# Windowed attention gated by routed expert outputs, with residual input

A Trainium2 kernel in raw Bass, and a series of changes to it. Each change is traced through the code, then its result is given.

The kernel normalises each sequence, routes rows to experts, sorts them into 128-row tiles, and runs the expert products in groups of four tiles before the attention phase. Attention works in units of eight heads: a step on unit `u` multiplies exponentials and values for `u`, finds row maxima for unit `u + 1` and projects unit `u + 2`, while the sync engine moves query and key parts through `parts_dram` into `q_stack` and `k_stack`. Two stacks alternate by `c`, and one PSUM tensor `ps` of eight banks is shared by both phases. Every engine runs its own instruction stream, and semaphores counted by hand order the engines and the DMAs. Float32 operands of `product` are split into a high and a low part, and each such product sums three of the four partial products.

## The inputs

The reference program's inputs, by name, type and shape:

~~~text
L0_attn_x: float32 [16, 512, 256]
L0_attn_w_in: float32 [768, 256]
L0_attn_b_in: float32 [768]
L0_attn_w_out: float32 [256, 256]
L0_attn_b_out: float32 [256]
L0_ffn_gate_w: float32 [8, 256]
L0_ffn_w_gate: float32 [8, 128, 256]
L0_ffn_w_up: float32 [8, 128, 256]
L0_ffn_w_down: float32 [8, 256, 128]
~~~

## The kernel

This version passes the check below. Parts that the changes do not touch are left out, as marked.

~~~python
from contextlib import ExitStack
import concourse.bass as bass
from concourse import mybir
ALU = mybir.AluOpType
ACT = mybir.ActivationFunctionType
F32 = mybir.dt.float32
F32R = mybir.dt.float32r
BF16 = mybir.dt.bfloat16
I32 = mybir.dt.int32
U32 = mybir.dt.uint32
AX_X = mybir.AxisListType.X
P = 128
NEG = -1e30
EPS = 1e-5
PRODUCTS = ((0, 0), (0, 1), (1, 0))
def build(nc, x, w_qkv_t, b_in, w_out_t, b_out, gate_t, w_gate_t, w_up_t, w_down_t, out):
    SEQS, T, D = x.shape
    E, _, I = w_gate_t.shape
    HEADS = 16
    HD = D // HEADS
    N = SEQS * T
    TILES = N // P
    QT = T // P
    DC = D // P
    UNIT_HEADS = HEADS // 2
    PAIRS = UNIT_HEADS // 2
    SCALE = 1.0 / HD ** 0.5
    FT = TILES + E
    FG = FT // 4
    ROWS = FT * P
    assert (T, D, I, HD, QT, FT % 4) == (512, 256, 128, 16, 4, 0)
    x_g = x.rearrange("s (t p) d -> s p t d", p=P)
    out_g = out.rearrange("s (t p) d -> s p t d", p=P)
    xn_dram = nc.dram_tensor("xn_scratch", [SEQS, P, QT, D], F32).ap()
    sorted_dram = nc.dram_tensor("sorted_scratch", [ROWS, D], F32).ap()
    y_dram = nc.dram_tensor("expert_out_scratch", [ROWS, D], F32).ap()
    parts_dram = nc.dram_tensor("parts_scratch", [2, 6, P, T], F32).ap()
    with ExitStack() as ctx:
        def sb(name, shape, dt=F32):
            return ctx.enter_context(nc.sbuf_tensor(name, shape, dt))
        ident = sb("ident", [P, P])
        upper_b = sb("upper_b", [P, P], BF16)
        ones_b = sb("ones_b", [P, P], BF16)
        mask = sb("mask", [P, 3, P])
        ones64 = sb("ones64", [P, TILES])
        eps_t = sb("eps_t", [P, 1])
        b_qk = sb("b_qk", [P, 4])
        b_v = sb("b_v", [P, D])
        b_o = sb("b_o", [P, D])
# ... lines 50 to 85 left out
        KEY_ROWS = slice(0, 6 * HD)
        MAX_ROWS = slice(6 * HD, 6 * HD + 2)
# ... lines 88 to 105 left out
        hid_t = sb("hid_t", [P, 2, 4 * P], F32R)
        ctx_t = hid_t[:, :, 0:DC * P].rearrange("p a (c t) -> p a c t", c=DC)
        tanh_y = raw[:, 0:2].rearrange("p a n -> p (a n)").rearrange("p (t d) -> p t d", t=4)
        ps = ctx.enter_context(nc.psum_tensor("ps", [P, 8, T], F32))
        names = """small_loaded weights_loaded weights_split consts_pool x_loaded0 x_loaded1 bn_done stats_done sd_done
            rstd_done xn_done xn_stored0 xn_stored1 rows_turned rows_hi rows_lo logits_done logits_copied logits_turned logits_kept routed route_link
            tanh_done onehot_ready counts_done positions_ready xn_again0 xn_again1 scaled padded pos_copied scattered0
            scattered1 experts_in0 experts_in1 experts_turned experts_hi experts_lo gu_done tanh_g_done act_g_done hid_done hid_turned
            hid_hi hid_lo y_done tanh_y_done y_ready y_stored0 y_stored1 next_loaded next_turned next_hi next_lo proj_done
            parts_hi parts_lo parts_written v_done v_staged v_copied stack_ready0 stack_ready1 s_done s_maxed max_hi
            max_lo max_turned max_evacuated m_ready0 m_ready1 st_done ex_done masked pv_done raw_done
            raw_turned recip_done ctx_done ctx_turned ctx_hi ctx_lo o_done sum_done gated_done residual_loaded
            residual_ready y_gathered out_ready out_stored ones_ready waits_passed""".split()
        sem = {name: ctx.enter_context(nc.semaphore(name)) for name in names}
        def carried(eng):
            eng.sem_inc(sem["waits_passed"], 1)
        def later(i, n):
            return not isinstance(i, int) or i >= n
        def product(dst, lhs, rhs, chunks, mm):
            todo = [(c, a, b) for c in range(chunks) for a, b in PRODUCTS]
            for n, (c, a, b) in enumerate(todo):
                last = mm(dst, lhs(a, c), rhs(b, c), start=(n == 0), stop=(n == len(todo) - 1))
            return last
        class Step:
            def __init__(self, i, c):
# ... lines 131 to 141 left out
        OUTPUT_JOBS = [
# ... lines 143 to 145 left out
        none = (None, None)
        def attention(eng, step):
            for i in (-1, 0, 1):
                for c in range(2):
                    step(i, c, Step(i, c))
            with eng.Fori(2, SEQS - 2) as i:
                for c in range(2):
                    step(i, c, Step(i, c))
            for i in range(SEQS - 2, SEQS + 1):
                for c in range(2):
                    step(i, c, Step(i, c))
        def key_span(tile):
            lo, hi = max(0, tile - 1), min(QT - 1, tile + 1)
            return lo, hi - lo + 1
        def store_parts(eng, c):
            for n in range(3):
                eng.dma_start(parts_dram[c, 2 * n:2 * n + 2].rearrange("b r t -> r b t"), parts[:, n:n + 2]).then_inc(
                    sem["parts_written"], 16)
        block = ctx.enter_context(nc.Block())
        @block.sync
        def _(sp):
            sp.dma_start(stage_gate, gate_t.rearrange("(c p) e -> p c e", p=P)).then_inc(sem["weights_loaded"], 16)
            sp.dma_start(x_in[:, 0], x_g[0]).then_inc(sem["x_loaded0"], 16)
            sp.dma_start(stage_qkv, w_qkv_t.rearrange("(c p) n -> p c n", p=P)).then_inc(sem["weights_loaded"], 16)
            sp.dma_start(stage_o, w_out_t.rearrange("(c p) n -> p c n", p=P)).then_inc(sem["weights_loaded"], 16)
            for n in range(4):
                sp.dma_start(b_qk[:, n:n + 1], b_in[n * P:(n + 1) * P].rearrange("(p o) -> p o", o=1)).then_inc(
                    sem["small_loaded"], 16)
            sp.dma_start(b_v[:], b_in[2 * D:3 * D].partition_broadcast(P)).then_inc(sem["small_loaded"], 16)
            sp.dma_start(b_o[:], b_out.partition_broadcast(P)).then_inc(sem["small_loaded"], 16)
            def load_rows(i, b, first=False):
                if not first:
                    sp.wait_ge(sem["xn_done"], i - 1)
                    carried(sp)
                sp.dma_start(x_in[:, b], x_g[i]).then_inc(sem[f"x_loaded{b}"], 16)
            def store_rows(i, b):
                sp.wait_ge(sem["xn_done"], i + 1)
                carried(sp)
                sp.dma_start(xn_dram[i], xn[:, b]).then_inc(sem[f"xn_stored{b}"], 16)
# ... lines 185 to 199 left out
            sp.dma_start(dn, w_down_t.rearrange("e i n -> i e n")).then_inc(sem["weights_loaded"], 16)
            sp.wait_ge(sem["xn_stored0"], 8 * SEQS)
            sp.wait_ge(sem["xn_stored1"], 8 * SEQS)
            sp.wait_ge(sem["rows_turned"], SEQS)
            sp.dma_start(xn[:, 0], xn_dram[0]).then_inc(sem["xn_again0"], 16)
            sp.dma_start(xn[:, 1], xn_dram[1]).then_inc(sem["xn_again1"], 16)
            sp.dma_start(x_next[:], xn_dram[0]).then_inc(sem["next_loaded"], 16)
            with sp.Fori(1, SEQS // 2) as pair:
                for b in range(2):
                    sp.wait_ge(sem["scaled"], 2 * pair + b - 1)
                    carried(sp)
                    sp.dma_start(xn[:, b], xn_dram[2 * pair + b]).then_inc(sem[f"xn_again{b}"], 16)
            sp.wait_ge(sem["scattered0"], 8 * TILES)
            sp.wait_ge(sem["scattered1"], 8 * TILES)
            sp.wait_ge(sem["padded"], 16 * E)
            xs_dram = sorted_dram.rearrange("(k t p) d -> k p t d", p=P, t=4)
            ys_dram = y_dram.rearrange("(k t p) d -> k p t d", p=P, t=4)
            def experts_load(k, b, first=False):
                if not first:
                    sp.wait_ge(sem["experts_turned"], k - 1)
                    carried(sp)
                sp.dma_start(xs[b], xs_dram[k]).then_inc(sem[f"experts_in{b}"], 16)
            def experts_store(k, b):
                sp.wait_ge(sem["y_ready"], k + 1)
                carried(sp)
                sp.dma_start(ys_dram[k], y_out[b]).then_inc(sem[f"y_stored{b}"], 16)
            experts_load(0, 0, first=True)
            experts_load(1, 1, first=True)
            for k in range(2, 5):
                experts_load(k, k % 2)
            with sp.Fori(0, FG // 2 - 3) as pair:
                for b in range(2):
                    experts_store(2 * pair + b, b)
                    experts_load(2 * pair + b + 5, 1 - b)
            experts_store(FG - 6, 0)
            experts_load(FG - 1, 1)
            for k in range(FG - 5, FG):
                experts_store(k, k % 2)
            def store_maxima(u, g, c):
                sp.wait_ge(sem["max_evacuated"], 2 * u + g + 1)
                carried(sp)
                for h in range(4):
                    stacked = PAIRS * (h % 2) + 2 * g + h // 2
                    sp.dma_start(q_stack[c][MAX_ROWS, stacked, :].bitcast(F32), max_t[2 * h:2 * h + 2, :]).then_inc(
                        sem[f"m_ready{g}"], 16)
            def load_stack(u, g, c):
                src = parts_dram[c].rearrange("b (j d p) t -> j b d (p t)", j=2, d=HD)[:, :, :, 2 * g * T:2 * (g + 1) * T]
                for j in range(2):
                    rows, h = slice(3 * HD * j, 3 * HD * (j + 1)), PAIRS * j + 2 * g
                    for n, dst in enumerate((q_stack[c][rows, h:h + 2, :], k_stack[c][rows, 2 * g:2 * g + 2, :])):
                        sp.dma_start(dst.rearrange("r p t -> r (p t)").bitcast(F32), src[j][3 * n:3 * n + 3]).then_inc(
                            sem[f"stack_ready{g}"], 16)
            sp.wait_ge(sem["parts_written"], 96)
            load_stack(0, 0, 0)
            load_stack(0, 1, 0)
            def step(i, c, has):
                u = has.u
                if has.load_next:
                    sp.wait_ge(sem["next_turned"], 2 * (i + 2))
                    carried(sp)
                    sp.dma_start(x_next[:], xn_dram[i + 2]).then_inc(sem["next_loaded"], 16)
                if isinstance(i, int) and i == -1 and c == 0:
                    for g in range(2):
                        sp.wait_ge(sem[f"stack_ready{g}"], 64)
                        load_stack(1, g, 1)
                if has.maxima_end:
                    store_maxima(u, 1, c)
                if has.project:
                    sp.wait_ge(sem["parts_lo"], 2 * (u + 2) + 2)
                    carried(sp)
                    store_parts(sp, c)
                    sp.wait_ge(sem["parts_written"], 48 * (u + 3))
                    carried(sp)
                    sp.wait_ge(sem["st_done"], 32 * u + 16)
                    carried(sp)
                    sp.wait_ge(sem["stack_ready0"], 64 * (u + 2))
                    carried(sp)
                    load_stack(u + 2, 0, c)
                if has.maxima:
                    store_maxima(u + 1, 0, 1 - c)
                if has.project:
                    sp.wait_ge(sem["st_done"], 32 * u + 32)
                    carried(sp)
                    sp.wait_ge(sem["stack_ready1"], 64 * (u + 2))
                    carried(sp)
                    load_stack(u + 2, 1, c)
                if c == 1 and has.output:
                    sp.wait_ge(sem["out_ready"], 4 * i)
                    carried(sp)
                    sp.dma_start(out_g[i - 1], gated).then_inc(sem["out_stored"], 16)
                if c == 1 and has.probs:
                    if isinstance(i, int) and i == 0:
                        sp.wait_ge(sem["y_stored0"], 8 * FG)
                        sp.wait_ge(sem["y_stored1"], 8 * FG)
                    sp.dma_start(xn[:, 0], xn_dram[i]).then_inc(sem["residual_loaded"], 16)
                    sp.dma_start(x_in[:, 0], x_g[i]).then_inc(sem["residual_loaded"], 16)
            attention(sp, step)
            sp.wait_ge(sem["out_stored"], 16 * SEQS)
        @block.gpsimd
        def _(pool):
# ... lines 300 to 319 left out
            g.iota(small[:, 0], pattern=[[P, E]], base=0, channel_multiplier=1,
                   allow_small_or_imprecise_dtypes=True).then_inc(sem["consts_pool"], 1)
            def rows_at(ap):
                return bass.IndirectOffsetOnAxis(ap=ap, axis=0)
            pool.wait_ge(sem["positions_ready"], 1)
            for n in range(E):
                g.indirect_dma_start(out=sorted_dram[:, :], out_offset=rows_at(pad_position[:, n:n + 1]),
                                     in_=zero_rows, in_offset=None).then_inc(sem["padded"], 16)
            def scatter(i, b, first=False):
                if not first:
# ... lines 330 to 336 left out
                for t in range(4):
                    g.indirect_dma_start(out=sorted_dram[:, :], out_offset=rows_at(pos4[:, b, t:t + 1]),
                                         in_=x_in[:, b, t, :], in_offset=None).then_inc(sem[f"scattered{b}"], 16)
            scatter(0, 0, first=True)
            scatter(1, 1, first=True)
            with pool.Fori(1, SEQS // 2) as pair:
                scatter(2 * pair, 0)
                scatter(2 * pair + 1, 1)
            pool.wait_ge(sem["gu_done"], FG)
            for c in range(2):
                last = g.memset(k_stack[c][P - 32:P].bitcast(F32), 1.0)
            last.then_inc(sem["ones_ready"], 1)
            pool.wait_ge(sem["ones_ready"], 1)
            pool.wait_ge(sem["small_loaded"], 96)
            pool.wait_ge(sem["y_stored0"], 8 * FG)
            pool.wait_ge(sem["y_stored1"], 8 * FG)
            def step(i, c, has):
                u = has.u
                for n in range(8):
                    if has.probs:
                        item = n % 4
                        lo, span = key_span(item)
                        pool.wait_ge(sem["ex_done"], 32 * u + 4 * n + 4)
                        carried(pool)
                        if item > 0:
                            v = probs[:, item, :, 0:P]
                            last = g.affine_select(out=v, in_=v, compare_op=ALU.is_ge, fill=0.0, base=0,
                                                   pattern=[[0, 4], [1, P]], channel_multiplier=-1)
                        if item < QT - 1:
                            v = probs[:, item, :, (span - 1) * P:span * P]
                            last = g.affine_select(out=v, in_=v, compare_op=ALU.is_ge, fill=0.0, base=0,
                                                   pattern=[[0, 4], [-1, P]], channel_multiplier=1)
                        last.then_inc(sem["masked"], 1)
                    if n == 1 and has.maxima:
                        if c == 1 or not later(i, 0):
                            pool.wait_ge(sem["v_staged"], 2 * (i + 2))
                            carried(pool)
                        if later(u if isinstance(i, int) else i, 1):
                            pool.wait_ge(sem["pv_done"], 8 * u)
                            carried(pool)
                        half = (1 - c) * UNIT_HEADS
                        g.tensor_copy(v_aug[1 - c][:, :, :, 0:HD],
                                      v_stage[:, :, half:half + UNIT_HEADS, :]).then_inc(sem["v_copied"], 1)
                    if c == 0 and n in (2, 3, 4, 5) and has.output:
                        if n == 2:
                            pool.wait_ge(sem["residual_loaded"], 32 * i)
                            carried(pool)
                        g.tensor_tensor(xn[:, 0, n - 2], xn[:, 0, n - 2], b_o[:], ALU.add).then_inc(
                            sem["residual_ready"], 1)
                    kind, t = OUTPUT_JOBS[c].get(n - 1, none) if n else ((OUTPUT_JOBS[0][7]) if c else none)
                    if kind == "out" and has.output:
                        pool.wait_ge(sem["gated_done"], 4 * (i - 1) + t + 1)
                        carried(pool)
                        g.tensor_tensor(gated[:, t], gated[:, t], x_in[:, 0, t], ALU.add).then_inc(sem["out_ready"], 1)
                    if c == 1 and n >= 6 and has.probs:
                        if n == 6:
                            if later(i, 1):
                                pool.wait_ge(sem["y_gathered"], 64 * i)
                                carried(pool)
                            g.tensor_copy(pos4[:, 0], position[:, bass.ds(i * 4, 4)]).then_inc(sem["pos_copied"], 1)
                            pool.wait_ge(sem["pos_copied"], SEQS + i + 1)
                            carried(pool)
                            if later(i, 1):
                                pool.wait_ge(sem["gated_done"], 4 * i)
                                carried(pool)
                        for t in (0, 1) if n == 6 else (2, 3):
                            g.indirect_dma_start(out=y_in[:, t, :], out_offset=None, in_=y_dram[:, :],
                                                 in_offset=rows_at(pos4[:, 0, t:t + 1])).then_inc(sem["y_gathered"], 16)
            attention(pool, step)
        @block.scalar
        def _(act):
            a = nc.scalar
            def deviation(i, b):
                act.wait_ge(sem["stats_done"], i + 1)
                a.activation(sd[:, b, :], mv[:, b, :, 1], ACT.Sqrt, bias=eps_t[:]).then_inc(sem["sd_done"], 1)
            def rows_hi(i, b, first=False):
                act.wait_ge(sem["rows_turned"], i + 1)
                if not first:
                    act.wait_ge(sem["logits_done"], i - 1)
                a.activation(xt[b][:, 0], ps[:, 2 * b:2 * b + 2, :], ACT.Copy).then_inc(sem["rows_hi"], 1)
            def copy_logits(i, b, first=False):
                act.wait_ge(sem["logits_done"], i + 1)
                if not first:
                    act.wait_ge(sem["logits_turned"], i - 1)
                a.activation(logits_t[0:E, b], ps[0:E, 4 + b, :], ACT.Copy).then_inc(sem["logits_copied"], 1)
# ... lines 422 to 437 left out
                rows_hi(2 * pair, 0)
            copy_logits(SEQS - 2, 0)
            rows_hi(SEQS - 1, 1)
            copy_logits(SEQS - 1, 1)
            act.wait_ge(sem["routed"], 1)
            a.activation(weight[:], top[:], ACT.Tanh, scale=0.5).then_inc(sem["tanh_done"], 1)
            def next_hi(job, ch):
                act.wait_ge(sem["next_turned"], job + 1)
                a.activation(xt[0][:, 0, ch], ps[:, 7, :], ACT.Copy).then_inc(sem["next_hi"], 1)
            def part_hi(w, c, n, first=False):
                act.wait_ge(sem["proj_done"], 2 * w + n + 1)
                if n == 0 and not first:
                    act.wait_ge(sem["parts_written"], 48 * w)
                col = 2 * n + c
                a.activation(parts[:, 1 + n].bitcast(F32R), ps[:, 7, :], ACT.Identity,
                             bias=b_qk[:, col:col + 1]).then_inc(sem["parts_hi"], 1)
            act.wait_ge(sem["small_loaded"], 96)
            next_hi(0, 0)
            next_hi(1, 1)
            for w in range(2):
                part_hi(w, w, 0, first=(w == 0))
                part_hi(w, w, 1)
                act.wait_ge(sem["parts_lo"], 2 * w + 2)
                store_parts(act, w)
            act.wait_ge(sem["parts_written"], 96)
            def two_banks(b):
                return ps[:, b:b + 2, :].rearrange("p b (t n) -> p (b t) n", t=2)
            def experts_hi(k, b, first=False):
                act.wait_ge(sem["experts_turned"], k + 1)
                if not first:
                    act.wait_ge(sem["gu_done"], k - 1)
                a.activation(xt[b][:, 0], ps[:, 0:2, :], ACT.Copy).then_inc(sem["experts_hi"], 1)
            def gate_tanh(k, first=False):
                act.wait_ge(sem["gu_done"], k + 1)
                if not first:
                    act.wait_ge(sem["hid_done"], k)
                a.activation(tanh_g, two_banks(2)[:, :, 0:I], ACT.Tanh, scale=0.5).then_inc(sem["tanh_g_done"], 1)
            def hid_hi(k, first=False):
                act.wait_ge(sem["hid_turned"], k + 1)
                if not first:
                    act.wait_ge(sem["y_done"], k)
                a.activation(hid_t[:, 0], ps[:, 4, :], ACT.Copy).then_inc(sem["hid_hi"], 1)
            def result_tanh(k, first=False):
                act.wait_ge(sem["y_done"], k + 1)
                if not first:
                    act.wait_ge(sem["y_ready"], k)
                a.activation(tanh_y, two_banks(5), ACT.Tanh, scale=0.5).then_inc(sem["tanh_y_done"], 1)
            experts_hi(0, 0, first=True)
# ... lines 486 to 505 left out
            def step(i, c, has):
                u = has.u
                def exp(n, h):
                    lo, span = key_span(n % 4)
                    e = 4 * n + h
                    act.wait_ge(sem["st_done"], 32 * u + e + 1)
                    if h == 0 and (not isinstance(i, int) or 8 * u + n - 3 > 0):
                        act.wait_ge(sem["pv_done"], 8 * u + n - 3)
                    a.activation(probs[:, n % 4, h, 0:span * P], ps[:, 4 + e % 2, 0:span * P], ACT.Exp,
                                 scale=SCALE).then_inc(sem["ex_done"], 1)
                for n in range(8):
                    if has.probs:
                        exp(n, 0)
                        exp(n, 1)
                    if has.project and n == 0:
                        part_hi(u + 2, c, 0)
                    if has.project and n == 2:
                        part_hi(u + 2, c, 1)
                    if has.turn and n in (3, 5):
                        next_hi(2 * (i + 2) + n // 5, n // 5)
                    if has.probs:
                        exp(n, 2)
                        exp(n, 3)
                    if n == 0 and has.probs_end or n == 4 and has.probs:
                        act.wait_ge(sem["pv_done"], 8 * u + n)
                        if n == 4 and c == 0 and later(i, 1):
                            act.wait_ge(sem["raw_turned"], 4 * i)
                        a.activation(raw[:, (2 * c + n // 4 - 1) % 4], ps[:, 6, :], ACT.Copy).then_inc(
                            sem["raw_done"], 1)
                    kind, t = OUTPUT_JOBS[c].get(n, none)
                    if kind == "back" and has.output:
                        act.wait_ge(sem["ctx_turned"], 4 * (i - 1) + t + 1)
                        a.activation(ctx_t[:, 0], ps[:, 3, 0:DC * P].rearrange("p (c t) -> p c t", c=DC),
                                     ACT.Copy).then_inc(sem["ctx_hi"], 1)
            attention(act, step)
        @block.vector
        def _(dve):
            v = nc.vector
            links = [0]
            def link(ins):
                links[0] += 1
                ins.then_inc(sem["route_link"], 1)
                dve.wait_ge(sem["route_link"], links[0])
            v.memset(ones64[:], 1.0)
            v.memset(zero_rows, 0.0)
            for c in range(2):
                v.memset(v_aug[c][:], 1.0)
            def split(dst, src):
                link(v.tensor_copy(dst(0), src))
                return v.tensor_tensor(dst(1), src, dst(0).bitcast(F32), ALU.subtract)
            dve.wait_ge(sem["weights_loaded"], 48)
            split(lambda h: w_gl[:, h], stage_gate).then_inc(sem["weights_split"], 1)
            split(lambda h: w_qkv[:, h], stage_qkv).then_inc(sem["weights_split"], 1)
            split(lambda h: w_o[:, h], stage_o).then_inc(sem["weights_split"], 1)
            def statistics(i, b):
                dve.wait_ge(sem[f"x_loaded{b}"], 8 * (i - b) + 16)
# ... lines 562 to 581 left out
            def rows_lo(i, b):
                dve.wait_ge(sem["rows_hi"], i + 1)
                v.tensor_tensor(xt[b][:, 1], ps[:, 2 * b:2 * b + 2, :], xt[b][:, 0].bitcast(F32),
                                ALU.subtract).then_inc(sem["rows_lo"], 1)
            def keep_logits(i, b):
                dve.wait_ge(sem["logits_turned"], i + 1)
                v.tensor_copy(logits[:, bass.ds(i * QT, QT), :],
                              ps[:, 6 + b, 0:QT * E].rearrange("p (t e) -> p t e", t=QT)).then_inc(sem["logits_kept"], 1)
# ... lines 590 to 678 left out
            dve.wait_ge(sem["weights_loaded"], 16 * 8)
            split(lambda h: w_gu[:, h], stage[:, 0:E * DC * 2 * I]).then_inc(sem["weights_split"], 1)
            split(lambda h: w_dn[:, h], stage[:, E * DC * 2 * I:]).then_inc(sem["weights_split"], 1)
            def next_lo(job, ch):
                dve.wait_ge(sem["next_hi"], job + 1)
                v.tensor_tensor(xt[0][:, 1, ch], ps[:, 7, :], xt[0][:, 0, ch].bitcast(F32), ALU.subtract).then_inc(
                    sem["next_lo"], 1)
# ... lines 686 to 718 left out
            def two_banks(b):
                return ps[:, b:b + 2, :].rearrange("p b (t n) -> p (b t) n", t=2)
            def experts_lo(k, b):
                dve.wait_ge(sem["experts_hi"], k + 1)
                v.tensor_tensor(xt[b][:, 1], ps[:, 0:2, :], xt[b][:, 0].bitcast(F32), ALU.subtract).then_inc(
                    sem["experts_lo"], 1)
            def hid_lo(k):
                dve.wait_ge(sem["hid_hi"], k + 1)
                v.tensor_tensor(hid_t[:, 1], ps[:, 4, :], hid_t[:, 0].bitcast(F32), ALU.subtract).then_inc(sem["hid_lo"], 1)
            def gate(k, first=False):
# ... lines 729 to 734 left out
                v.scalar_tensor_tensor(out=hid, in0=act_g, scalar=0.5, in1=two_banks(2)[:, :, I:2 * I], op0=ALU.mult,
                                       op1=ALU.mult).then_inc(sem["hid_done"], 1)
            def result(k, b, first=False):
                dve.wait_ge(sem["tanh_y_done"], k + 1)
                if not first:
                    dve.wait_ge(sem[f"y_stored{b}"], 8 * (k - b))
                v.scalar_tensor_tensor(out=y_out[b], in0=tanh_y, scalar=1.0, in1=two_banks(5), op0=ALU.add,
                                       op1=ALU.mult).then_inc(sem["y_ready"], 1)
            experts_lo(0, 0)
            experts_lo(1, 1)
# ... lines 745 to 765 left out
            def step(i, c, has):
# ... lines 767 to 776 left out
                def evacuate_maxima(w, g):
                    m = 2 * w + g
                    dve.wait_ge(sem["max_turned"], m + 1)
                    if not isinstance(m, int) or m > 0:
                        dve.wait_ge(sem[f"m_ready{1 - g}"], 64 * (w + g))
                    v.tensor_copy(max_t[:], ps[0:8, 7, :]).then_inc(sem["max_evacuated"], 1)
                def row_max(n):
                    head, tile = n // 4, n % 4
# ... lines 785 to 788 left out
                    v.tensor_tensor_reduce(out=ps[:, n % 3, 0:span * P], in0=ps[:, n % 3, 0:span * P],
                                           in1=mask[:, first:first + span].rearrange("p b k -> p (b k)"),
                                           scale=-1.0, scalar=-NEG, op0=ALU.add, op1=ALU.min,
                                           accum_out=neg_max[:, head // 4, tile, head % 4:head % 4 + 1]).then_inc(
                        sem["s_maxed"], 1)
                for n in range(8):
# ... lines 795 to 818 left out
                    if kind == "turn" and has.output:
                        view = ps[:, 3, :].rearrange("p (h d) -> p h d", d=32)
                        dve.wait_ge(sem["raw_turned"], done + 1)
                        v.reciprocal(recip[:], view[:, :, HD]).then_inc(sem["recip_done"], 1)
                        dve.wait_ge(sem["recip_done"], done + 1)
                        if t == 0 and later(i, 2):
                            dve.wait_ge(sem["ctx_turned"], done)
                        v.tensor_tensor(ctx_n[:, t], view[:, :, 0:HD],
                                        recip[:].unsqueeze(2).to_broadcast([P, HEADS, HD]), ALU.mult).then_inc(
                            sem["ctx_done"], 1)
                    if kind == "back" and has.output:
                        dve.wait_ge(sem["ctx_hi"], done + 1)
                        v.tensor_tensor(ctx_t[:, 1], ps[:, 3, 0:DC * P].rearrange("p (c t) -> p c t", c=DC),
                                        ctx_t[:, 0].bitcast(F32), ALU.subtract).then_inc(sem["ctx_lo"], 1)
                    if kind == "out" and has.output:
                        dve.wait_ge(sem["o_done"], done + 1)
                        dve.wait_ge(sem["residual_ready"], done + 1)
                        v.tensor_tensor(s_sum[:], ps[:, 3, 0:D], xn[:, 0, t], ALU.add).then_inc(sem["sum_done"], 1)
                        dve.wait_ge(sem["sum_done"], done + 1)
                        if t == 0:
                            dve.wait_ge(sem["y_gathered"], 64 * i)
                            if later(i, 2):
                                dve.wait_ge(sem["out_stored"], 16 * (i - 1))
                        v.scalar_tensor_tensor(out=gated[:, t], in0=y_in[:, t], scalar=0.5, in1=s_sum[:], op0=ALU.mult,
                                               op1=ALU.mult).then_inc(sem["gated_done"], 1)
            attention(dve, step)
        @block.tensor
        def _(pe):
# ... lines 847 to 902 left out
            def project(w, c, n):
                off = n * D + c * P
                product(ps[:, 7, :], lambda a, ch: w_qkv[:, a, ch, off:off + P],
                        lambda a, ch: xt[0][:, a, ch, :], DC, mm).then_inc(sem["proj_done"], 1)
# ... lines 907 to 938 left out
            def experts_of(k):
                word = pe.value_load(experts_word[0:1, bass.ds(k, 1)], min_val=0, max_val=E ** 4 - 1)
                return [word // E ** t % E for t in range(4)]
            def front_products(k, b, first=False):
                e = experts_of(k)
                pe.wait_ge(sem["experts_lo"], k + 1)
                if not first:
                    pe.wait_ge(sem["hid_done"], k)
                for t in range(4):
                    last = product(ps[:, 2 + t // 2, (t % 2) * 2 * I:(t % 2 + 1) * 2 * I],
                                   lambda a, c: xt[b][:, a, c, t * P:(t + 1) * P],
                                   lambda a, c: w_gu[:, a, bass.ds(e[t] * (DC * 2 * I) + c * 2 * I, 2 * I)], DC, mm)
                last.then_inc(sem["gu_done"], 1)
            def back_turn(k, first=False):
                pe.wait_ge(sem["hid_done"], k + 1)
                if not first:
                    pe.wait_ge(sem["hid_lo"], k)
                for t in range(4):
                    last = tr(ps[:, 4, t * P:(t + 1) * P], hid[:, t, :], ident[:])
                last.then_inc(sem["hid_turned"], 1)
            def back_products(k, first=False):
                e = experts_of(k)
                pe.wait_ge(sem["hid_lo"], k + 1)
                if not first:
                    pe.wait_ge(sem["y_ready"], k)
                for t in range(4):
                    last = product(ps[:, 5 + t // 2, (t % 2) * D:(t % 2 + 1) * D],
                                   lambda a, c: hid_t[:, a, t * P:(t + 1) * P],
                                   lambda a, c: w_dn[:, a, bass.ds(e[t] * D, D)], 1, mm)
                last.then_inc(sem["y_done"], 1)
# ... lines 969 to 977 left out
            with pe.Fori(1, FG // 2 - 1) as pair:
                for b in range(2):
                    k = 2 * pair + b
                    front_products(k, b)
                    back_products(k - 1)
                    front_turn(k + 2, b)
                    back_turn(k)
            for b, k in enumerate((FG - 2, FG - 1)):
                front_products(k, b)
                back_products(k - 1)
                back_turn(k)
            back_products(FG - 1)
            pe.wait_ge(sem["y_ready"], FG)
            def step(i, c, has):
                u = has.u
                def turn_maxima(w, g):
                    pe.wait_ge(sem["max_lo"], 2 * w + g + 1)
                    for t in range(QT):
                        last = tr(ps[0:8, 7, t * P:(t + 1) * P], max_parts[:, t].rearrange("p h l -> p (h l)"), ident[:])
                    last.then_inc(sem["max_turned"], 1)
                def spare_job(n):
                    if has.project and n == 0:
                        if c == 0:
                            pe.wait_ge(sem["next_lo"], 2 * (i + 2))
                        else:
                            pe.wait_ge(sem["v_staged"], 2 * (i + 2))
                        project(u + 2, c, 0)
                    if has.maxima_end and n == 1:
                        if has.project:
                            pe.wait_ge(sem["parts_lo"], 2 * (u + 2) + 1)
                        else:
                            pe.wait_ge(sem["max_evacuated"], 2 * u + 1)
                        turn_maxima(u, 1)
                    if has.project and n == 2:
                        if has.maxima_end:
                            pe.wait_ge(sem["max_evacuated"], 2 * u + 2)
                        else:
                            pe.wait_ge(sem["parts_lo"], 2 * (u + 2) + 1)
# ... lines 1016 to 1022 left out
                    if has.maxima and n == 4:
# ... lines 1024 to 1029 left out
                        else:
                            pe.wait_ge(sem["max_evacuated"], 2 * u + 2)
                        turn_maxima(u + 1, 0)
                    if has.project and c == 0 and n == 5:
                        if has.maxima:
                            pe.wait_ge(sem["max_evacuated"], 2 * (u + 1) + 1)
                        else:
                            pe.wait_ge(sem["v_staged"], 2 * (i + 1) + 1)
                        project_values(i + 1, 1)
                    if has.turn and n == 5:
                        pe.wait_ge(sem["max_evacuated"], 2 * (u + 1) + 1)
                        turn_next(2 * (i + 2) + 1, 1)
                def output_job(n):
# ... lines 1043 to 1046 left out
                    if kind == "turn":
                        if t == 0:
                            pe.wait_ge(sem["raw_done"], 4 * i)
                            if later(i, 2):
                                pe.wait_ge(sem["sum_done"], done)
                        else:
                            pe.wait_ge(sem["ctx_done"], done)
                        for g in range(4):
                            last = tr(ps[:, 3, g * P:(g + 1) * P], raw[:, g, t * P:(t + 1) * P], ident[:])
                        last.then_inc(sem["raw_turned"], 1)
                    elif kind == "back":
                        if t == 0:
                            pe.wait_ge(sem["ctx_done"], 4 * i)
                        else:
                            pe.wait_ge(sem["sum_done"], done)
                        flat = ctx_n[:, t].rearrange("p h d -> p (h d)")
                        for ch in range(DC):
                            last = tr(ps[:, 3, ch * P:(ch + 1) * P], flat[:, ch * P:(ch + 1) * P], ident[:])
                        last.then_inc(sem["ctx_turned"], 1)
                    else:
                        pe.wait_ge(sem["ctx_lo"], done + 1)
                        product(ps[:, 3, 0:D], lambda a, ch: ctx_t[:, a, ch, :], lambda a, ch: w_o[:, a, ch, :], DC,
                                mm).then_inc(sem["o_done"], 1)
                def scores_t(n, h):
                    g, item = n // 4, n % 4
                    lo, span = key_span(item)
                    pair, j = 2 * g + h // 2, h % 2
                    e = 4 * n + h
                    if item == 0 and h == 0:
                        pe.wait_ge(sem[f"m_ready{g}"], 64 * (u + 1))
                    if not isinstance(i, int) or 32 * u + e >= 2:
                        pe.wait_ge(sem["ex_done"], 32 * u + e - 1)
                    mm(ps[:, 4 + e % 2, 0:span * P], k_stack[c][0:MAX_ROWS.stop, pair, item * P:(item + 1) * P],
                       q_stack[c][0:MAX_ROWS.stop, PAIRS * j + pair, lo * P:(lo + span) * P], start=True,
                       stop=True).then_inc(sem["st_done"], 1)
                def scores(n):
                    head, tile = n // 4, n % 4
                    pair, j = head // 2, head % 2
                    lo, span = key_span(tile)
                    if n % 16 == 0:
                        pe.wait_ge(sem[f"stack_ready{head // 4}"], 64 * (u + 2))
                    if not isinstance(i, int) or 32 * (u + 1) + n >= 3:
                        pe.wait_ge(sem["s_maxed"], 32 * (u + 1) + (n - 2 if n >= 2 else n - 1))
                    mm(ps[:, n % 3, 0:span * P], q_stack[1 - c][KEY_ROWS, PAIRS * j + pair, tile * P:(tile + 1) * P],
                       k_stack[1 - c][KEY_ROWS, pair, lo * P:(lo + span) * P], start=True, stop=True).then_inc(
                        sem["s_done"], 1)
                def context(w, half, n):
                    g, item = n // 4, n % 4
                    lo, span = key_span(item)
                    pe.wait_ge(sem["masked"], 8 * w + n + 1)
                    if item == 0:
                        if not isinstance(i, int) or 2 * w + g > 0:
                            pe.wait_ge(sem["raw_done"], 2 * w + g)
                        if g == 0:
                            pe.wait_ge(sem["v_copied"], w + 1)
                    for h in range(4):
                        last = mm(ps[32 * h:32 * h + 32, 6, lo * P:(lo + span) * P], v_aug[half][:, item, 4 * g + h, :],
                                  probs[:, item, h, 0:span * P], start=(item == 0), stop=(item == QT - 1),
                                  tile_position=(0, 32 * h), skip_group_check=True)
                    last.then_inc(sem["pv_done"], 1)
                def score_items(n, h):
                    if has.probs:
                        scores_t(n, h)
                    if has.maxima:
                        scores(4 * n + h)
                for n in range(8):
                    score_items(n, 0)
                    score_items(n, 1)
                    spare_job(n)
                    score_items(n, 2)
                    score_items(n, 3)
                    if n == 0 and has.probs_end:
                        context(u - 1, 1 - c, 7)
                    elif n > 0 and has.probs:
                        context(u, c, n - 1)
                    output_job(n)
            pe.wait_ge(sem["ones_ready"], 1)
            attention(pe, step)
def kernel(**inputs):
# ... lines 1126 to 1129 left out
    def by_unit(a):
        qk, v = a[:512], a[512:]
        qk = qk.reshape((2, 2, 4, 2, 16) + a.shape[1:])
        qk = np.moveaxis(qk, 2, 4).reshape((512,) + a.shape[1:])
        return np.concatenate([qk, v])
# ... lines 1135 to 1147 left out
    args = [nc.dram_tensor(k, list(a.shape), mybir.dt.from_np(a.dtype), kind="ExternalInput").ap()
            for k, a in arrays.items()]
    shape = list(arrays["x"].shape)
    args.append(nc.dram_tensor("out", shape, F32, kind="ExternalOutput").ap())
# ... lines 1152 to 1155 left out
~~~

## The check

Each version is built for the chip and then run in the instruction-level simulator with its race detector on. The run must end, and the outputs must be finite and agree with the reference within bounds. A version can fail by a data race (a PSUM bank conflict among them), a semaphore race, a deadlock, NaN or inf, wrong values, a read of memory that it has not written, or a refusal by the build. The simulator fills memory that was never written with NaN and refuses most reads of bytes that still belong to an earlier tile.

## Change 1, to the kernel above

~~~diff
--- before.py
+++ after.py
@@ -34,7 +34,7 @@
     xn_dram = nc.dram_tensor("xn_scratch", [SEQS, P, QT, D], F32).ap()
     sorted_dram = nc.dram_tensor("sorted_scratch", [ROWS, D], F32).ap()
     y_dram = nc.dram_tensor("expert_out_scratch", [ROWS, D], F32).ap()
-    parts_dram = nc.dram_tensor("parts_scratch", [2, 6, P, T], F32).ap()
+    parts_dram = nc.dram_tensor("parts_scratch", [2, 4, P, T], F32).ap()
     with ExitStack() as ctx:
         def sb(name, shape, dt=F32):
             return ctx.enter_context(nc.sbuf_tensor(name, shape, dt))
@@ -157,10 +157,6 @@
         def key_span(tile):
             lo, hi = max(0, tile - 1), min(QT - 1, tile + 1)
             return lo, hi - lo + 1
-        def store_parts(eng, c):
-            for n in range(3):
-                eng.dma_start(parts_dram[c, 2 * n:2 * n + 2].rearrange("b r t -> r b t"), parts[:, n:n + 2]).then_inc(
-                    sem["parts_written"], 16)
         block = ctx.enter_context(nc.Block())
         @block.sync
         def _(sp):
@@ -243,13 +239,17 @@
                     sp.dma_start(q_stack[c][MAX_ROWS, stacked, :].bitcast(F32), max_t[2 * h:2 * h + 2, :]).then_inc(
                         sem[f"m_ready{g}"], 16)
             def load_stack(u, g, c):
-                src = parts_dram[c].rearrange("b (j d p) t -> j b d (p t)", j=2, d=HD)[:, :, :, 2 * g * T:2 * (g + 1) * T]
+                src = parts_dram[c].rearrange("b (j d p) t -> j d b (p t)", j=2, d=HD)[:, :, :, 2 * g * T:2 * (g + 1) * T]
                 for j in range(2):
-                    rows, h = slice(3 * HD * j, 3 * HD * (j + 1)), PAIRS * j + 2 * g
-                    for n, dst in enumerate((q_stack[c][rows, h:h + 2, :], k_stack[c][rows, 2 * g:2 * g + 2, :])):
-                        sp.dma_start(dst.rearrange("r p t -> r (p t)").bitcast(F32), src[j][3 * n:3 * n + 3]).then_inc(
-                            sem[f"stack_ready{g}"], 16)
-            sp.wait_ge(sem["parts_written"], 96)
+                    r, h = 3 * HD * j, PAIRS * j + 2 * g
+                    q_dst = q_stack[c][:, h:h + 2, :].rearrange("r p t -> r (p t)").bitcast(F32)
+                    k_dst = k_stack[c][:, 2 * g:2 * g + 2, :].rearrange("r p t -> r (p t)").bitcast(F32)
+                    done = sem[f"stack_ready{g}"]
+                    sp.dma_start(q_dst[r:r + 2 * HD], src[j][:, 0:2].rearrange("d b n -> b d n")).then_inc(done, 16)
+                    sp.dma_start(q_dst[r + 2 * HD:r + 3 * HD], src[j][:, 1]).then_inc(done, 16)
+                    sp.dma_start(k_dst[r:r + HD], src[j][:, 2]).then_inc(done, 16)
+                    sp.dma_start(k_dst[r + HD:r + 3 * HD], src[j][:, 2:4].rearrange("d b n -> b d n")).then_inc(done, 16)
+            sp.wait_ge(sem["parts_written"], 32)
             load_stack(0, 0, 0)
             load_stack(0, 1, 0)
             def step(i, c, has):
@@ -260,19 +260,19 @@
                     sp.dma_start(x_next[:], xn_dram[i + 2]).then_inc(sem["next_loaded"], 16)
                 if isinstance(i, int) and i == -1 and c == 0:
                     for g in range(2):
-                        sp.wait_ge(sem[f"stack_ready{g}"], 64)
+                        sp.wait_ge(sem[f"stack_ready{g}"], 128)
                         load_stack(1, g, 1)
                 if has.maxima_end:
                     store_maxima(u, 1, c)
                 if has.project:
                     sp.wait_ge(sem["parts_lo"], 2 * (u + 2) + 2)
                     carried(sp)
-                    store_parts(sp, c)
-                    sp.wait_ge(sem["parts_written"], 48 * (u + 3))
+                    sp.dma_start(parts_dram[c].rearrange("b r t -> r b t"), parts[:]).then_inc(sem["parts_written"], 16)
+                    sp.wait_ge(sem["parts_written"], 16 * (u + 3))
                     carried(sp)
                     sp.wait_ge(sem["st_done"], 32 * u + 16)
                     carried(sp)
-                    sp.wait_ge(sem["stack_ready0"], 64 * (u + 2))
+                    sp.wait_ge(sem["stack_ready0"], 128 * (u + 2))
                     carried(sp)
                     load_stack(u + 2, 0, c)
                 if has.maxima:
@@ -447,7 +447,7 @@
             def part_hi(w, c, n, first=False):
                 act.wait_ge(sem["proj_done"], 2 * w + n + 1)
                 if n == 0 and not first:
-                    act.wait_ge(sem["parts_written"], 48 * w)
+                    act.wait_ge(sem["parts_written"], 16 * w)
                 col = 2 * n + c
                 a.activation(parts[:, 1 + n].bitcast(F32R), ps[:, 7, :], ACT.Identity,
                              bias=b_qk[:, col:col + 1]).then_inc(sem["parts_hi"], 1)
@@ -458,8 +458,8 @@
                 part_hi(w, w, 0, first=(w == 0))
                 part_hi(w, w, 1)
                 act.wait_ge(sem["parts_lo"], 2 * w + 2)
-                store_parts(act, w)
-            act.wait_ge(sem["parts_written"], 96)
+                act.dma_start(parts_dram[w].rearrange("b r t -> r b t"), parts[:]).then_inc(sem["parts_written"], 16)
+            act.wait_ge(sem["parts_written"], 32)
             def two_banks(b):
                 return ps[:, b:b + 2, :].rearrange("p b (t n) -> p (b t) n", t=2)
             def experts_hi(k, b, first=False):
@@ -1084,7 +1084,7 @@
                     pair, j = head // 2, head % 2
                     lo, span = key_span(tile)
                     if n % 16 == 0:
-                        pe.wait_ge(sem[f"stack_ready{head // 4}"], 64 * (u + 2))
+                        pe.wait_ge(sem[f"stack_ready{head // 4}"], 128 * (u + 2))
                     if not isinstance(i, int) or 32 * (u + 1) + n >= 3:
                         pe.wait_ge(sem["s_maxed"], 32 * (u + 1) + (n - 2 if n >= 2 else n - 1))
                     mm(ps[:, n % 3, 0:span * P], q_stack[1 - c][KEY_ROWS, PAIRS * j + pair, tile * P:(tile + 1) * P],
~~~

The change stores each of the four blocks of `parts` once in `parts_dram`, has `load_stack` duplicate blocks through four DMAs per `j`, and rewrites most `parts_written` and `stack_ready` counts. Two things are to be checked: whether the four DMAs fill `q_stack` and `k_stack` rows as the six-block layout did, and whether the kept `stack_ready1` wait of `64 * (u + 2)` leaves `load_stack(u + 2, 1, c)` ordered.

`store_parts` wrote blocks (0, 1), (1, 2) and (2, 3) of `parts`, so the query rows took 0, 1, 1 and the key rows 2, 2, 3. `parts_dram` now holds blocks 0 to 3 once. With `HD` at 16, `q_dst[r:r + 2 * HD]` takes blocks 0 and 1, and the next 16 rows take block 1. `k_dst[r:r + HD]` takes block 2, and the next 32 rows take blocks 2 and 3. The rows hold the same blocks as before.

A store adds 16 to `parts_written`, so `16 * (u + 3)` covers units 0 to `u + 2`. A `load_stack` adds 2 × 4 × 16 = 128. Before `load_stack(u + 2, 1, c)` the sync engine waits for `st_done` at `32 * u + 32`. On the tensor engine, `scores(16)` of unit `u + 1` sits between `scores_t(4, 0)` and `scores_t(4, 1)` and waits for `stack_ready1` at `128 * (u + 2)`. The last `scores_t` follows it. When `64 * (u + 2)` is tested, the counter already stands at `128 * (u + 2)`, no increment is outstanding, and unit `u` has had its last group 1 read.

Verdict: it passes the check.

Result: the version passed the check.

## Change 2, to the kernel above

This one passes the check and is taken as given; a later change starts from it.

~~~diff
--- before.py
+++ after.py
@@ -115,7 +115,7 @@
             parts_hi parts_lo parts_written v_done v_staged v_copied stack_ready0 stack_ready1 s_done s_maxed max_hi
             max_lo max_turned max_evacuated m_ready0 m_ready1 st_done ex_done masked pv_done raw_done
             raw_turned recip_done ctx_done ctx_turned ctx_hi ctx_lo o_done sum_done gated_done residual_loaded
-            residual_ready y_gathered out_ready out_stored ones_ready waits_passed""".split()
+            residual_ready y_gathered out_ready out_stored ones_ready first_queries_ready waits_passed""".split()
         sem = {name: ctx.enter_context(nc.semaphore(name)) for name in names}
         def carried(eng):
             eng.sem_inc(sem["waits_passed"], 1)
@@ -209,6 +209,24 @@
                     sp.wait_ge(sem["scaled"], 2 * pair + b - 1)
                     carried(sp)
                     sp.dma_start(xn[:, b], xn_dram[2 * pair + b]).then_inc(sem[f"xn_again{b}"], 16)
+            def store_maxima(u, g, c):
+                sp.wait_ge(sem["max_evacuated"], 2 * u + g + 1)
+                carried(sp)
+                for h in range(4):
+                    stacked = PAIRS * (h % 2) + 2 * g + h // 2
+                    sp.dma_start(q_stack[c][MAX_ROWS, stacked, :].bitcast(F32), max_t[2 * h:2 * h + 2, :]).then_inc(
+                        sem[f"m_ready{g}"], 16)
+            def load_stack(g, c, n, done=None):
+                src = parts_dram[c].rearrange("b (j d p) t -> j b d (p t)", j=2, d=HD)[:, :, :, 2 * g * T:2 * (g + 1) * T]
+                for j in range(2):
+                    rows, h = slice(3 * HD * j, 3 * HD * (j + 1)), PAIRS * j + 2 * g
+                    dst = k_stack[c][rows, 2 * g:2 * g + 2, :] if n else q_stack[c][rows, h:h + 2, :]
+                    sp.dma_start(dst.rearrange("r p t -> r (p t)").bitcast(F32), src[j][3 * n:3 * n + 3]).then_inc(
+                        done or sem[f"stack_ready{g}"], 16)
+            sp.wait_ge(sem["parts_written"], 96)
+            for c in range(2):
+                for g in range(2):
+                    load_stack(g, c, 0, sem["first_queries_ready"])
             sp.wait_ge(sem["scattered0"], 8 * TILES)
             sp.wait_ge(sem["scattered1"], 8 * TILES)
             sp.wait_ge(sem["padded"], 16 * E)
@@ -233,25 +251,13 @@
                     experts_load(2 * pair + b + 5, 1 - b)
             experts_store(FG - 6, 0)
             experts_load(FG - 1, 1)
-            for k in range(FG - 5, FG):
+            for k in range(FG - 5, FG - 2):
                 experts_store(k, k % 2)
-            def store_maxima(u, g, c):
-                sp.wait_ge(sem["max_evacuated"], 2 * u + g + 1)
-                carried(sp)
-                for h in range(4):
-                    stacked = PAIRS * (h % 2) + 2 * g + h // 2
-                    sp.dma_start(q_stack[c][MAX_ROWS, stacked, :].bitcast(F32), max_t[2 * h:2 * h + 2, :]).then_inc(
-                        sem[f"m_ready{g}"], 16)
-            def load_stack(u, g, c):
-                src = parts_dram[c].rearrange("b (j d p) t -> j b d (p t)", j=2, d=HD)[:, :, :, 2 * g * T:2 * (g + 1) * T]
-                for j in range(2):
-                    rows, h = slice(3 * HD * j, 3 * HD * (j + 1)), PAIRS * j + 2 * g
-                    for n, dst in enumerate((q_stack[c][rows, h:h + 2, :], k_stack[c][rows, 2 * g:2 * g + 2, :])):
-                        sp.dma_start(dst.rearrange("r p t -> r (p t)").bitcast(F32), src[j][3 * n:3 * n + 3]).then_inc(
-                            sem[f"stack_ready{g}"], 16)
-            sp.wait_ge(sem["parts_written"], 96)
-            load_stack(0, 0, 0)
-            load_stack(0, 1, 0)
+            sp.wait_ge(sem["gu_done"], FG)
+            load_stack(0, 0, 1)
+            load_stack(1, 0, 1)
+            experts_store(FG - 2, 0)
+            experts_store(FG - 1, 1)
             def step(i, c, has):
                 u = has.u
                 if has.load_next:
@@ -260,8 +266,8 @@
                     sp.dma_start(x_next[:], xn_dram[i + 2]).then_inc(sem["next_loaded"], 16)
                 if isinstance(i, int) and i == -1 and c == 0:
                     for g in range(2):
-                        sp.wait_ge(sem[f"stack_ready{g}"], 64)
-                        load_stack(1, g, 1)
+                        sp.wait_ge(sem[f"stack_ready{g}"], 32)
+                        load_stack(g, 1, 1)
                 if has.maxima_end:
                     store_maxima(u, 1, c)
                 if has.project:
@@ -272,17 +278,19 @@
                     carried(sp)
                     sp.wait_ge(sem["st_done"], 32 * u + 16)
                     carried(sp)
-                    sp.wait_ge(sem["stack_ready0"], 64 * (u + 2))
+                    sp.wait_ge(sem["stack_ready0"], 64 * (u + 1))
                     carried(sp)
-                    load_stack(u + 2, 0, c)
+                    load_stack(0, c, 0)
+                    load_stack(0, c, 1)
                 if has.maxima:
                     store_maxima(u + 1, 0, 1 - c)
                 if has.project:
                     sp.wait_ge(sem["st_done"], 32 * u + 32)
                     carried(sp)
-                    sp.wait_ge(sem["stack_ready1"], 64 * (u + 2))
+                    sp.wait_ge(sem["stack_ready1"], 64 * (u + 1))
                     carried(sp)
-                    load_stack(u + 2, 1, c)
+                    load_stack(1, c, 0)
+                    load_stack(1, c, 1)
                 if c == 1 and has.output:
                     sp.wait_ge(sem["out_ready"], 4 * i)
                     carried(sp)
@@ -1084,7 +1092,11 @@
                     pair, j = head // 2, head % 2
                     lo, span = key_span(tile)
                     if n % 16 == 0:
-                        pe.wait_ge(sem[f"stack_ready{head // 4}"], 64 * (u + 2))
+                        if isinstance(u, int) and u == -1:
+                            pe.wait_ge(sem["first_queries_ready"], 128)
+                            pe.wait_ge(sem[f"stack_ready{head // 4}"], 32)
+                        else:
+                            pe.wait_ge(sem[f"stack_ready{head // 4}"], 64 * (u + 1))
                     if not isinstance(i, int) or 32 * (u + 1) + n >= 3:
                         pe.wait_ge(sem["s_maxed"], 32 * (u + 1) + (n - 2 if n >= 2 else n - 1))
                     mm(ps[:, n % 3, 0:span * P], q_stack[1 - c][KEY_ROWS, PAIRS * j + pair, tile * P:(tile + 1) * P],
@@ -1109,6 +1121,8 @@
                         scores_t(n, h)
                     if has.maxima:
                         scores(4 * n + h)
+                if isinstance(i, int) and i == 0 and c == 0:
+                    pe.wait_ge(sem["y_ready"], FG)
                 for n in range(8):
                     score_items(n, 0)
                     score_items(n, 1)
~~~

## Change 3, to the kernel above

~~~diff
--- before.py
+++ after.py
@@ -987,7 +987,7 @@
                 back_products(k - 1)
                 back_turn(k)
             back_products(FG - 1)
-            pe.wait_ge(sem["y_ready"], FG)
+            pe.wait_ge(sem["hid_done"], FG)
             def step(i, c, has):
                 u = has.u
                 def turn_maxima(w, g):
~~~

The change makes the tensor engine wait for `hid_done` instead of `y_ready` to reach `FG` before attention begins. Two things are to be checked: whether the banks of `ps` that `scores` writes first have no expert-phase reader left, and whether `result_tanh` and `result` have finished with banks 5 and 6 before `scores_t` and `context` write them.

`scores` writes banks `n % 3`, which are 0, 1 and 2. Banks 0 and 1 are read by `experts_hi` and `experts_lo`. `front_products` for `FG - 1` waits for `experts_lo` at `FG`, and `experts_lo` itself waits for `experts_hi`. Bank 2 is read by `gate_tanh` and `gate`. Inside the expert phase, `front_products` rewrites banks 2 and 3 once `hid_done` reaches `k`, so `hid_done` at `FG` releases them by the same rule.

`result_tanh` and `result` read `two_banks(5)`, banks 5 and 6. `result` waits for `tanh_y_done`, so `y_ready` at `FG` means both have finished. The sync engine's `experts_store(k, k % 2)` with `k` = `FG - 1` waits for that value, and only afterwards does it issue `load_stack(0, 0, 0)`. The first `scores` waits for the 64 increments of that load, and `scores_t` and `context` come later on the same engine. Bank 4 was released earlier, because `back_products(FG - 1)` waits for `hid_lo` at `FG`. No write to a bank precedes its last expert-phase read.

Verdict: it passes the check.

Result: the version passed the check.

## Change 4, on top of change 2

~~~diff
--- before.py
+++ after.py
@@ -995,7 +995,7 @@
                 back_products(k - 1)
                 back_turn(k)
             back_products(FG - 1)
-            pe.wait_ge(sem["y_ready"], FG)
+            pe.wait_ge(sem["hid_done"], FG)
             def step(i, c, has):
                 u = has.u
                 def turn_maxima(w, g):
@@ -1121,8 +1121,6 @@
                         scores_t(n, h)
                     if has.maxima:
                         scores(4 * n + h)
-                if isinstance(i, int) and i == 0 and c == 0:
-                    pe.wait_ge(sem["y_ready"], FG)
                 for n in range(8):
                     score_items(n, 0)
                     score_items(n, 1)
~~~

The change replaces the tensor engine's `y_ready` wait before attention with one on `hid_done` and drops the `y_ready` wait at the start of step 0. Two things are to be checked: whether the `m_ready{g}` wait in `scores_t` orders its writes to banks 4 and 5 after `result`, and whether the first `context` write to bank 6 comes after its last expert-phase read.

`scores_t` writes banks `4 + e % 2`. Bank 4 was released when `back_products(FG - 1)` waited for `hid_lo` at `FG`. Bank 5 is read by `result_tanh` and `result` through `two_banks(5)`. For unit 0, `scores_t` first waits for `m_ready0` at `64 * (u + 1)` = 64. Those 64 come from the four DMAs of `store_maxima(0, 0, 0)`, which the sync engine issues inside attention, after `experts_store(FG - 1, 1)` has waited for `y_ready` at `FG`. `result` waits for `tanh_y_done`, so both readers have finished before bank 5 is written.

The first `context` call has `w` = 0 and `n` = 0 and waits for `masked` at 1. gpsimd raises `masked` only in attention, after waiting for `y_stored0` and `y_stored1` at `8 * FG`. Each buffer has `FG / 2` stores of 16, so all have landed, and the last one was issued after `y_ready` reached `FG`. Bank 6 has no expert-phase reader left. The `scores` matmuls that run earlier write banks 0 to 2, which `experts_lo` and `hid_done` at `FG` release.

Verdict: it passes the check.

Result: the version passed the check.

## Change 5, on top of change 4

~~~diff
--- before.py
+++ after.py
@@ -266,7 +266,6 @@
                     sp.dma_start(x_next[:], xn_dram[i + 2]).then_inc(sem["next_loaded"], 16)
                 if isinstance(i, int) and i == -1 and c == 0:
                     for g in range(2):
-                        sp.wait_ge(sem[f"stack_ready{g}"], 32)
                         load_stack(g, 1, 1)
                 if has.maxima_end:
                     store_maxima(u, 1, c)
@@ -1121,6 +1120,8 @@
                         scores_t(n, h)
                     if has.maxima:
                         scores(4 * n + h)
+                if isinstance(i, int) and i == 0 and c == 0:
+                    pe.wait_ge(sem["y_ready"], FG)
                 for n in range(8):
                     score_items(n, 0)
                     score_items(n, 1)
~~~

The change removes the sync engine's `stack_ready{g}` wait before `load_stack(g, 1, 1)` and restores the tensor engine's `y_ready` wait at the start of step 0. Two things are to be checked: whether the restored `y_ready` wait can be met without work that comes after it, and whether 32 on `stack_ready{g}` proves to `scores` that unit 0's keys have landed.

`y_ready` reaches `FG` through `result(FG - 1)`, which needs `y_done`, `tanh_y_done` and an earlier store of its `y_out` buffer. The tensor engine's share, `back_products(FG - 1)`, precedes attention, and the sync engine's `experts_store(FG - 1, 1)` waits for the same `FG` before its own attention. The restored wait depends on nothing behind it and can be met.

In the version it starts from, queries count on `first_queries_ready`, and `load_stack(0, 0, 1)` puts two DMAs of 16 on `stack_ready0`, 32 for unit 0's keys. With the wait removed, `load_stack(0, 1, 1)` adds two more of 16 for unit 1 while the first two may be in flight. The Trainium skill, in "DMA: Bandwidth & Descriptors", states that early completions of a second DMA on a shared semaphore can fill the count of the first.

For `u` = -1, `scores` waits for 32 and reads `k_stack[0]`. Sixteen from each load also makes 32, and no line orders unit 1's increments after that wait. It is a semaphore race, and on a chip half of unit 0's group 0 key rows may be missing.

Verdict: it fails with a semaphore race.

Result: the version failed with a semaphore race.

~~~text
SemaphoreRace: SP (I-250) increments semaphore 161:stack_ready0 from 32 to 48 and is not ordered after PE (I-6453)'s wait for it >= 32, which can be met by SP (I-237) (incremented it to 16), SP (I-238) (incremented it to 32) and also by SP (I-238) (incremented it to 32) and this update: on hardware the wait may pass after either.
~~~
